# Four attention layers, most with gated experts, over a batch of four

A Trainium2 kernel in raw Bass, and a series of changes to it. Each change is traced through the code, then its result is given.

Each engine has its own instruction stream. The four compute engines run the four layers in turn, looping over the 4 batch elements with `Fori`; `sync` joins layers 2 and 3. The activations stay on chip in `x_all`, are updated in place by `residual`, and are stored once at the end. `Jobs` hands out PSUM banks round robin: the tensor engine fills a bank and raises one semaphore, and the named engine empties it and raises another. `Attention` staggers score, maximum, exponential, transpose and product steps across engines with counted waits, and layer 2 splits its queries and keys into three bf16 parts that pass through DRAM into `stack`. At the end of each iteration the other engines in the loop drain and raise `fin`, and `pool` clears the per-iteration semaphores before releasing them through a `go` semaphore.

## The inputs

The reference program's inputs, by name, type and shape:

~~~text
L0_attn_x: float32 [4, 512, 128]
L0_attn_Wk: float32 [128, 128]
L0_attn_Wq: float32 [128, 128]
L0_attn_Wv: float32 [128, 128]
L0_attn_Wa: float32 [128, 128]
L0_attn_Wb: float32 [128, 128]
L0_ffn_Wg: float32 [128, 8]
L0_ffn_We: float32 [8, 128, 128]
L0_ffn_be: float32 [8, 128]
L1_attn_Wq: float32 [128, 1024]
L1_attn_Wk: float32 [128, 1024]
L1_attn_Wv: float32 [128, 1024]
L1_attn_Wo: float32 [1024, 128]
L1_attn_bo: float32 [128]
L1_ffn_router_W: float32 [128, 15]
L1_ffn_router_b: float32 [15]
L1_ffn_sW1: float32 [128, 128]
L1_ffn_sb1: float32 [128]
L1_ffn_sW2: float32 [128, 128]
L1_ffn_sb2: float32 [128]
L1_ffn_eW1: float32 [15, 128, 128]
L1_ffn_eb1: float32 [15, 128]
L1_ffn_eW2: float32 [15, 128, 128]
L1_ffn_eb2: float32 [15, 128]
L2_attn_Wk: float32 [128, 128]
L2_attn_Wq: float32 [128, 128]
L2_attn_Wv: float32 [128, 128]
L2_attn_Wo: float32 [128, 128]
L2_attn_bo: float32 [128]
L2_attn_kln_g: float32 [8]
L2_attn_kln_b: float32 [8]
L2_attn_qln_g: float32 [8]
L2_attn_qln_b: float32 [8]
L2_ffn_Wq: float32 [4, 128, 128]
L2_ffn_bq: float32 [4, 128]
L2_ffn_Wk: float32 [4, 128, 128]
L2_ffn_bk: float32 [4, 128]
L2_ffn_Wv: float32 [4, 128, 128]
L2_ffn_bv: float32 [4, 128]
L2_ffn_Wg1: float32 [128, 128]
L2_ffn_bg1: float32 [128]
L2_ffn_Wg2: float32 [128, 4]
L2_ffn_bg2: float32 [4]
L2_ffn_Wo: float32 [128, 128]
L2_ffn_bo: float32 [128]
L3_attn_Wq: float32 [128, 128]
L3_attn_Wk: float32 [128, 128]
L3_attn_Wv: float32 [128, 128]
L3_attn_Wo: float32 [128, 128]
L3_attn_b_o: float32 [128]
L3_attn_rel_k_emb: float32 [65, 8]
L3_attn_rel_v_emb: float32 [65, 8]
L3_ffn_up: float32 [8, 256, 128]
L3_ffn_gate: float32 [8, 256, 128]
L3_ffn_down: float32 [8, 128, 256]
L3_ffn_router: float32 [8, 128]
L3_ffn_w_up_s: float32 [256, 128]
L3_ffn_w_gate_s: float32 [256, 128]
L3_ffn_w_down_s: float32 [128, 256]
~~~

## The kernel

This version passes the check below. Parts that the changes do not touch are left out, as marked.

~~~python
import concourse.bass as bass
from concourse import mybir
from contextlib import ExitStack
import numpy as np
B, S, D = 4, 512, 128
NTT = S // 128
EPS = 1e-5
L1_HEADS, L1_DH = 16, 64
HEADS, DH = 16, 8
L1_EXPERTS = 16
L0_EXPERTS = 8
L3_EXPERTS, L3_HID = 9, 256
MAX_REL = 32
BAND = 127
WIN = 96
A_ROW = 224
GROW = 32
NPARTS = 3
STACK = NPARTS * NPARTS * DH
NEG = -1e30
class Steps:
    def __init__(self, eng, sem):
        self.eng, self.sem, self.n = eng, sem, 0
    def add(self, ins):
        ins.then_inc(self.sem, 1)
        self.n += 1
    def settle(self):
        self.eng.wait_ge(self.sem, self.n)
class Jobs:
    def __init__(self, banks, filled, emptied, jobs):
        self.banks, self.filled, self.emptied = banks, filled, emptied
        self.names = [n for n, _ in jobs]
        self.engines = [e for _, e in jobs]
    def bank(self, name):
        return self.banks[self.names.index(name) % len(self.banks)]
    def n_filled(self, name):
        return self.names.index(name) + 1
    def n_emptied(self, j):
        return self.emptied[self.engines[j]], self.engines[:j + 1].count(self.engines[j])
    def wait_free(self, pe, name):
        j = self.names.index(name) - len(self.banks)
        if j >= 0:
            pe.wait_ge(*self.n_emptied(j))
    def wait_filled(self, eng, name):
        eng.wait_ge(self.filled, self.n_filled(name))
    def wait_emptied(self, eng, name):
        eng.wait_ge(*self.n_emptied(self.names.index(name)))
    def wait_all_free(self, pe):
        for e in sorted(set(self.engines)):
            pe.wait_ge(self.emptied[e], self.engines.count(e))
def build(nc, T, out):
    f32, bf16 = mybir.dt.float32, mybir.dt.bfloat16
    ALU, ACT, AX = mybir.AluOpType, mybir.ActivationFunctionType, mybir.AxisListType
    ctx = ExitStack()
    with ctx:
        def sb(name, shape, dt=f32):
            return ctx.enter_context(nc.sbuf_tensor(name, shape, dt))
# ... lines 58 to 92 left out
        def ps(name):
            return ctx.enter_context(nc.psum_tensor(name, [128, 512], f32))
        bank_s = [ps(f"bank_s{i}") for i in range(3)]
        bank_t = [ps(f"bank_t{i}") for i in range(2)]
        bank_v = ps("bank_v")
        bank_m = [ps(f"bank_m{i}") for i in range(2)]
        bank_o = bank_m[1]
        score_banks = bank_s + bank_m[0:1]
        kept = {}
        for n in ("loaded", "w0", "w1", "w2", "w3", "consts", "stored", "go0", "go1", "go2", "go3",
                  "causal_set", "q1_zeroed", "stack_zeroed", "v_set", "zeroed", "half_set", "v3_set"):
            kept[n] = ctx.enter_context(nc.semaphore(n))
        s_esent = [ctx.enter_context(nc.semaphore(f"s_esent{i}")) for i in range(2)]
        s_askew = [ctx.enter_context(nc.semaphore(f"s_askew{i}")) for i in range(2)]
        SENT, SKEWED = 16 * 4 * NTT // 2, 16 * HEADS // 2
        cleared = {}
        def sem(name):
            cleared[name] = ctx.enter_context(nc.semaphore(name))
            return cleared[name]
# ... lines 112 to 137 left out
        def iterations(eng, go):
            return eng.Fori(0, B)
        def meet(eng, go, b):
            eng.drain().then_inc(fin, 1)
            eng.wait_ge(go, b + 1)
        def meet_sync(sp, go, b):
            meet(sp, go, b)
            sp.sem_inc(s_resumed, 1)
            sp.wait_ge(s_resumed, 1)
        def meet_and_clear(pool, go, b, others=4):
            pool.drain()
            pool.wait_ge(fin, others)
            pool.sem_clear(clear_range)
            pool.drain().then_inc(go, 1)
            pool.wait_ge(go, b + 1)
        def x_of(b):
            return x_all[:, bass.ds(b, 1), :, :].rearrange("p b t d -> p (b t) d")
        def flat(t3):
            return t3.rearrange("p t d -> p (t d)")
        def bank3(bank):
            return bank[:, :].rearrange("p (t d) -> p t d", t=NTT)
# ... lines 159 to 170 left out
        def inverse_deviation(pool):
            pool.wait_ge(s_var, NTT)
            pool.tensor_scalar(ln_rs[:, :], ln_mv[:, :, 1], EPS, None, ALU.add).then_inc(s_pool, 1)
            pool.wait_ge(s_pool, 1)
            pool.tensor_tensor(ln_rs[:, :], ln_rs[:, :], minus_half[:, 0:1].to_broadcast([128, NTT]), ALU.pow
                               ).then_inc(s_rstd, 1)
        def turn_xn(pe, A):
            for t in range(NTT):
                pe.wait_ge(s_xn, t + 1)
                last = pe.transpose(A.bank("X")[:, t * 128:(t + 1) * 128], xn[:, t, :], ident[:, :])
            last.then_inc(A.filled, 1)
        def evac(eng, A, name, dst, src=None, scale=None):
            A.wait_filled(eng, name)
            src = A.bank(name)[:, :] if src is None else src
            if eng is nc.scalar or A.engines[A.names.index(name)] == "act":
                ins = nc.scalar.activation(dst, src, ACT.Copy, scale=1.0 if scale is None else scale)
            elif scale is None:
                ins = nc.vector.tensor_copy(dst, src)
            else:
                ins = nc.vector.tensor_scalar(dst, src, scale, None, ALU.mult)
            ins.then_inc(A.emptied[A.engines[A.names.index(name)]], 1)
        def project(pe, A, name, w, rhs, n=S):
            A.wait_free(pe, name)
            pe.matmul(A.bank(name)[:, 0:n], w, rhs, start=True, stop=True).then_inc(A.filled, 1)
        def token_products(pe, A, name, rhs, width, lhs=None, bias=None):
            A.wait_free(pe, name)
# ... lines 197 to 219 left out
        def shifted(dve, d, logits, T_, E):
            d.add(dve.tensor_reduce(red[:, 0:T_], logits, AX.X, ALU.max))
            d.settle()
            dve.tensor_tensor(ex[:, 0:T_, 0:E], logits, red[:, 0:T_].unsqueeze(2).to_broadcast([128, T_, E]),
                              ALU.subtract).then_inc(s_lgsub, 1)
        def exp_logits(act, T_, E):
            act.wait_ge(s_lgsub, 1)
            act.activation(ex[:, 0:T_, 0:E], ex[:, 0:T_, 0:E], ACT.Exp).then_inc(s_exp, 1)
        def gates(dve, d, T_, E, of_all):
            d.settle()
# ... lines 230 to 238 left out
        def gated(dve, F, e, first=0):
            F.wait_filled(dve, f"Y{e}")
            if e - 1 - first > 0:
                dve.wait_ge(s_acc, e - 1 - first)
            dst = acc[:, :, :] if e < first else tmp[:, e % 2]
            dve.tensor_tensor(dst, bank3(F.bank(f"Y{e}")), gate[:, :, e:e + 1].to_broadcast([128, NTT, D]),
                              ALU.mult).then_inc(F.emptied["dve"], 1)
        def add_up(pool, F, es, base):
            for i, e in enumerate(es):
                F.wait_emptied(pool, f"Y{e}")
                if i:
                    pool.wait_ge(s_acc, i)
                elif base is not None:
                    F.wait_emptied(pool, base)
                pool.tensor_tensor(acc[:, :, :], acc[:, :, :], tmp[:, e % 2], ALU.add).then_inc(s_acc, 1)
        def silu_tanh(act, n):
            act.wait_ge(s_acc, n)
            act.activation(flat(tmp[:, 0]), acc_f, ACT.Tanh, scale=0.5).then_inc(s_e1, 1)
        def silu(dve, d):
            dve.wait_ge(s_e1, 1)
            dve.scalar_tensor_tensor(acc_f, flat(tmp[:, 0]), 1.0, acc_f, ALU.add, ALU.mult).then_inc(s_silu, 1)
            dve.wait_ge(s_silu, 1)
        def residual(dve, d, b, src):
            d.add(dve.scalar_tensor_tensor(tmp[:, 1], src, 0.5, acc[:, :, :], ALU.mult, ALU.mult))
            d.settle()
            x = x_of(b)
            dve.tensor_tensor(x, x, tmp[:, 1], ALU.add).then_inc(s_final, 1)
        class Attention:
            LAG = 3
            def __init__(self, which, per_group, R, scores, pv, wo, blocks=lambda k: NTT, heads=HEADS):
                self.s = att[which]
                self.heads, self.per_group, self.R = heads, per_group, R
                self.scores, self.pv_products, self.wo, self.blocks = scores, pv, wo, blocks
                self.nt = heads * NTT
                self.groups = heads // per_group
                self.per = per_group * NTT
                self.steps = self.nt + 10
            def wait_copied(self, eng, k):
                eng.wait_ge(self.s["ev_dve" if k % 2 == 0 else "ev_act"], k // 2 + 1)
            def at(self, tau, after):
                g, r = divmod(tau - after - self.LAG - (self.per - 1), self.per)
                return g if r == 0 and 0 <= g < self.groups else None
            def copy_tile(self, eng, k):
                h, i = divmod(k, NTT)
# ... lines 283 to 290 left out
                else:
                    nc.scalar.activation(dst, src, ACT.Copy).then_inc(self.s["ev_act"], 1)
            def spread_sums(self, pe, g, bank):
                rows = 128 // self.per_group
                for i in range(NTT):
                    for m in range(self.per_group):
                        k = (self.per_group * g + m) * NTT + i
                        last = pe.matmul(bank[rows * m:rows * m + rows, i * 128:(i + 1) * 128],
                                         rowsum[:, k:k + 1].to_broadcast([128, rows]), ident[:, :],
                                         start=True, stop=True, skip_group_check=True)
                return last
            def pe(self, pe):
                s = self.s
                for tau in range(self.steps):
                    if tau < self.nt:
                        if tau >= 4:
                            pe.wait_ge(s["exped"], tau - 3)
                        self.scores(pe, tau, score_banks[tau % 4]).then_inc(s["scored"], 1)
                    k = tau - self.LAG
                    if 0 <= k < self.nt:
                        pe.wait_ge(s["exped"], k + 1)
                        if k >= 2:
                            self.wait_copied(pe, k - 2)
                        for j in range(self.blocks(k)):
                            last = pe.transpose(bank_t[k % 2][:, j * 128:(j + 1) * 128],
                                                prob[:, k % 3, j * 128:(j + 1) * 128], ident[:, :])
                        last.then_inc(s["turned"], 1)
                    g = self.at(tau, 1)
                    if g is not None:
                        self.wait_copied(pe, self.per * (g + 1) - 1)
                        self.wait_copied(pe, self.per * (g + 1) - 2)
                        if g >= 1:
                            self.R.wait_emptied(pe, f"R{g - 1}")
                        self.pv_products(pe, g).then_inc(s["pv"], 1)
                    g = self.at(tau, 3)
                    if g is not None:
                        pe.wait_ge(s["inverted"], g + 1)
                        pe.wait_ge(s["craw"], g + 1)
                        self.spread_sums(pe, g, self.R.bank(f"R{g}")).then_inc(self.R.filled, 1)
                    g = self.at(tau, 5)
                    if g is not None:
                        self.R.wait_emptied(pe, f"R{g}")
                        for t in range(NTT):
                            last = pe.matmul(bank_o[:, t * 128:(t + 1) * 128], ctx_n[:, g % 2, t * 128:(t + 1) * 128],
# ... lines 335 to 337 left out
            def act(self, act):
                s = self.s
                for tau in range(self.steps):
                    if tau < self.nt:
                        act.wait_ge(s["maxed"], tau + 1)
                        if tau >= 3:
                            act.wait_ge(s["turned"], tau - 2)
                        n = self.blocks(tau) * 128
                        act.activation(prob[:, tau % 3, 0:n], score_banks[tau % 4][:, 0:n], ACT.Exp,
                                       bias=negmax[:, tau:tau + 1], accum_out=rowsum[:, tau:tau + 1]
                                       ).then_inc(s["exped"], 1)
                    k = tau - self.LAG
                    if 0 <= k < self.nt and k % 2 == 1:
                        self.copy_tile(act, k)
                    g = self.at(tau, 2)
                    if g is not None:
                        act.wait_ge(s["pv"], g + 1)
                        if g >= 1:
                            self.R.wait_emptied(act, f"R{g - 1}")
                        act.activation(ctx_raw[:, :], bank_v[:, :], ACT.Copy).then_inc(s["craw"], 1)
            def dve(self, dve):
                s = self.s
                for tau in range(self.steps):
                    if tau < self.nt:
                        dve.wait_ge(s["scored"], tau + 1)
                        n = self.blocks(tau) * 128
                        dve.tensor_reduce(negmax[:, tau:tau + 1], score_banks[tau % 4][:, 0:n], AX.X, ALU.max,
                                          negate=True).then_inc(s["maxed"], 1)
                    k = tau - self.LAG
                    if 0 <= k < self.nt and k % 2 == 0:
                        self.copy_tile(dve, k)
                    g = self.at(tau, 1)
                    if g is not None:
                        cols = rowsum[:, g * self.per:(g + 1) * self.per]
                        dve.wait_ge(s["exped"], (g + 1) * self.per)
                        dve.reciprocal(cols, cols).then_inc(s["inverted"], 1)
                    g = self.at(tau, 4)
                    if g is not None:
                        dve.wait_ge(s["craw"], g + 1)
                        self.R.wait_filled(dve, f"R{g}")
                        if g >= 2:
# ... lines 379 to 405 left out
        def loads_sync(sp):
            sp.dma_start(x_all[:, :, :, :].rearrange("p b t d -> p (b t) d"),
                         T["x"].rearrange("b (t p) d -> p (b t) d", p=128)).then_inc(kept["loaded"], 16)
            for n in ("ident", "causal", "tri", "ones_row"):
                dst = {"ident": ident, "causal": causal_f, "tri": tri, "ones_row": ones_row}[n]
                sp.dma_start(dst[tuple(slice(None) for _ in dst.shape)], T[n]).then_inc(kept["consts"], 16)
            for key, spec in (("w0", spec0), ("w1", spec1), ("w2", spec2)):
                for n, _ in spec:
                    sp.dma_start(w[n], T[n]).then_inc(kept[key], 16)
        def wait_weights(eng, key, n):
            eng.wait_ge(kept[key], 16 * n)
# ... lines 417 to 424 left out
        def l0_scores(pe, k, bank):
            return pe.matmul(bank[:, :], q0[:, k * 128:(k + 1) * 128], ak0, start=True, stop=True)
        def l0_attention():
            return Attention(0, 1, None, l0_scores, None, None, heads=1)
        def layer0_tensor(pe):
            wait_weights(pe, "consts", 4)
            wait_weights(pe, "w0", len(spec0))
            with iterations(pe, 0) as b:
                A, F, M = L0A(), L0F(), l0_attention()
# ... lines 434 to 456 left out
                for tau in range(NTT + 2):
                    if tau < NTT:
                        if tau >= 3:
                            pe.wait_ge(s["exped"], tau - 2)
                        l0_scores(pe, tau, bank_s[tau % 3]).then_inc(s["scored"], 1)
                    k = tau - 2
                    if k >= 0:
                        pe.wait_ge(s["exped"], k + 1)
                        if k >= 2:
                            M.wait_copied(pe, k - 2)
# ... lines 467 to 478 left out
        def layer0_scalar(act):
            wait_weights(act, "consts", 4)
            with iterations(act, 0) as b:
                A, F, M = L0A(), L0F(), l0_attention()
# ... lines 483 to 488 left out
                for tau in range(NTT + 2):
                    if tau < NTT:
# ... lines 491 to 493 left out
                        act.activation(prob[:, tau % 3, :], bank_s[tau % 3][:, :], ACT.Exp,
                                       bias=negmax[:, tau:tau + 1], accum_out=rowsum[:, tau:tau + 1]
                                       ).then_inc(s["exped"], 1)
                    if tau >= 2 and tau % 2 == 1:
                        M.copy_tile(act, tau - 2)
                silu_tanh(act, L0_EXPERTS)
                meet(act, kept["go0"], b)
        def layer0_vector(dve):
            wait_weights(dve, "loaded", 1)
            wait_weights(dve, "consts", 4)
            dve.tensor_copy(ident_b[:, :], ident[:, :])
            dve.tensor_copy(causal_b[:, :], causal_f[:, :]).then_inc(kept["causal_set"], 1)
            with iterations(dve, 0) as b:
                A, F, M = L0A(), L0F(), l0_attention()
                d = Steps(dve, s_dve)
                layer_norm(dve, b, d)
                E = L0_EXPERTS
# ... lines 511 to 523 left out
                for tau in range(NTT + 2):
                    if tau < NTT:
                        dve.wait_ge(s["scored"], tau + 1)
                        dve.tensor_reduce(negmax[:, tau:tau + 1], bank_s[tau % 3][:, :], AX.X, ALU.max,
                                          negate=True).then_inc(s["maxed"], 1)
                    if tau >= 2 and tau % 2 == 0:
                        M.copy_tile(dve, tau - 2)
                silu(dve, d)
                dve.wait_ge(s["pv"], 1)
                dve.wait_ge(s["exped"], NTT)
                d.add(dve.reciprocal(rowsum[:, 0:NTT], rowsum[:, 0:NTT]))
                d.settle()
# ... lines 536 to 540 left out
        def layer0_gpsimd(pool):
            pool.memset(minus_half[:, :], -0.5).then_inc(kept["half_set"], 1)
            pool.wait_ge(kept["half_set"], 1)
            with iterations(pool, 0) as b:
                F = L0F()
                inverse_deviation(pool)
                add_up(pool, F, range(L0_EXPERTS), "B")
                meet_and_clear(pool, kept["go0"], b, others=3)
        QK1 = [f"{m}{c}" for c in range(8) for m in "QK"]
        L1A = lambda: Jobs(bank_m, a_fill, {"act": a_act, "dve": a_dve},
                           [("X", "act"), ("LG", "dve")]
                           + [(n, "act" if n[0] == "Q" else "dve") for n in QK1]
                           + [(f"V{t}{i}", "dve" if i else "act") for t in range(NTT) for i in range(2)]
                           + [("GT", "dve")])
        L1F = lambda: Jobs(bank_s + bank_t, f_fill, {"act": f_act, "dve": f_dve},
                           [("B", "dve"), ("H0", "act")]
                           + [j for e in range(L1_EXPERTS)
                              for j in ([(f"H{e + 1}", "act")] if e + 1 < L1_EXPERTS else []) + [(f"Y{e}", "dve")]])
        L1R = lambda: Jobs([bank_v], r_fill, {"dve": r_dve}, [(f"R{g}", "dve") for g in range(8)])
        q1 = arena_f[:, 0:16 * S].rearrange("p (h s) -> p h s", h=L1_HEADS)
        k1 = arena_f[:, 16 * S:24 * S].rearrange("p (c s) -> p c s", c=8)
        v1 = arena_f[:, 24 * S:32 * S].rearrange("p (t n) -> p t n", t=NTT)
        hid = pt[:, 0]
        def l1_scores(pe, k, bank):
            h, i = divmod(k, NTT)
            return pe.matmul(bank[:, :], q1[:, h, i * 128:(i + 1) * 128], k1[:, h // 2, :], start=True, stop=True)
        def l1_pv(pe, g):
            for j in range(NTT):
                for m in range(2):
                    h = 2 * g + m
                    last = pe.matmul(bank_v[64 * m:64 * m + 64, :], v1[:, j, h * 64:(h + 1) * 64], pt[:, h % 4, j, :],
                                     start=(j == 0), stop=(j == NTT - 1), skip_group_check=True)
            return last
        def l1_attention():
            return Attention(0, 2, L1R(), l1_scores, l1_pv, w["w1_o"])
        def layer1_tensor(pe):
            wait_weights(pe, "w1", len(spec1))
            with iterations(pe, 1) as b:
                A, F, M = L1A(), L1F(), l1_attention()
# ... lines 580 to 611 left out
                meet(pe, kept["go1"], b)
        def layer1_scalar(act):
            wait_weights(act, "w1", len(spec1))
            with iterations(act, 1) as b:
                A, F, M = L1A(), L1F(), l1_attention()
                evac(act, A, "X", xnT[:, :])
                act.wait_ge(kept["q1_zeroed"], 1)
                for n in QK1:
                    if n[0] == "Q":
                        A.wait_filled(act, n)
                        for m in range(2):
                            rows = slice(64 * m, 64 * m + 64)
                            last = act.activation(q1[rows, 2 * int(n[1:]) + m, :], A.bank(n)[rows, :], ACT.Copy,
                                                  scale=L1_DH ** -0.5)
                        last.then_inc(a_act, 1)
                    if n == "Q1":
                        exp_logits(act, NTT, 15)
                for t in range(NTT):
                    evac(act, A, f"V{t}0", v1[:, t, 0:512])
                for e in range(L1_EXPERTS):
                    if e >= 4:
# ... lines 633 to 639 left out
        def layer1_vector(dve):
            with iterations(dve, 1) as b:
                A, F, M = L1A(), L1F(), l1_attention()
                d = Steps(dve, s_dve)
                layer_norm(dve, b, d)
                E = 15
# ... lines 646 to 662 left out
                silu(dve, d)
                M.dve(dve)
                dve.wait_ge(M.s["projected"], M.groups + 1)
                residual(dve, d, b, bank3(bank_o))
                meet(dve, kept["go1"], b)
        def layer1_gpsimd(pool):
            pool.memset(arena_f[:, 0:16 * S], 0.0).then_inc(kept["q1_zeroed"], 1)
            with iterations(pool, 1) as b:
                inverse_deviation(pool)
                add_up(pool, L1F(), range(L1_EXPERTS), "B")
                meet_and_clear(pool, kept["go1"], b, others=3)
        scratch = nc.dram_tensor("qk_parts", (4, NPARTS, 2, 128, S), bf16).ap()
        def stack(slot):
            return arena[:, slot * HEADS * S:(slot + 1) * HEADS * S].rearrange("p (h s) -> p h s", h=HEADS)
        def send_parts(sp, version, parts, ready, n, stored):
            sp.wait_ge(ready, n)
            sp.dma_start(scratch[version].rearrange("a q p s -> p (a q) s"), parts).then_inc(stored, 16)
        def fetch_stack(sp, version, which, slot, is_query, done):
            for s_ in range(NPARTS * NPARTS):
                part = s_ // NPARTS if is_query else s_ % NPARTS
                sp.dma_start(stack(slot)[s_ * DH:(s_ + 1) * DH],
                             scratch[version, part, which].rearrange("(h d) s -> d h s", d=DH)).then_inc(done, 16)
        N_FETCH = 16 * NPARTS * NPARTS
        class Split:
            def __init__(self, number, whole, parts):
                self.n, self.whole, self.parts = number, whole, parts
            def act(self, act):
                for i in range(2):
                    if i:
                        act.wait_ge(s_rest, 2 * self.n + 1)
                    act.activation(self.parts[:, i], self.whole, ACT.Copy).then_inc(s_round, 1)
            def dve(self, dve):
                for i in range(2):
                    dve.wait_ge(s_round, 2 * self.n + i + 1)
                    if i:
                        dve.wait_ge(s_rest, 2 * self.n + 1)
                    dst = self.parts[:, 2] if i else self.whole
                    dve.tensor_tensor(dst, self.whole, self.parts[:, i], ALU.subtract).then_inc(s_rest, 1)
        def part_view(words):
            return words.bitcast(bf16).rearrange("p (a n) -> p a n", a=NPARTS)
        L2A = lambda: Jobs(bank_m, a_fill, {"act": a_act, "dve": a_dve},
                           [("X", "act"), ("P1", "dve"), ("QK0", "dve"), ("QK1", "act"), ("P2", "dve"), ("VA", "act"),
                            ("WT", "dve"), ("FQ", "dve"), ("FK", "dve"), ("FV", "act"), ("QT", "act"), ("KT", "act")])
        L2R = lambda i: Jobs([bank_v], (r_fill, r2_fill)[i], {"dve": (r_dve, r2_dve)[i]},
                             [(f"R{g}", "dve") for g in range(4)])
        heads_qk = pt_f[:, 0:1024]
        heads_sq = pt_f[:, 1024:2048]
        whole2 = [pt_f[:, 2048:3072], pt_f[:, 3072:4096]]
        parts2 = [part_view(pt_f[:, 4096:5632]), part_view(pt_f[:, 5632:7168])]
        mixed_w = pt_f[:, 7168:7552]
# ... lines 713 to 716 left out
        def stacked_scores(first_slot, causal):
            def scores(pe, k, bank):
                h, i = divmod(k, NTT)
                n = (i + 1) * 128 if causal else S
                last = pe.matmul(bank[:, 0:n], stack(first_slot)[:, h, i * 128:(i + 1) * 128],
                                 stack(first_slot + 1)[:, h, 0:n], start=True, stop=not causal)
                if causal:
                    last = pe.matmul(bank[:, i * 128:n], ident_b[:, :], causal_b[:, :], start=False, stop=True)
                return last
            return scores
        def group_pv(causal):
            def pv(pe, g):
                for j in range(NTT):
                    c = j * 128 if causal else 0
                    for m in range(4):
                        last = pe.matmul(bank_v[GROW * m:GROW * (m + 1), c:S], v_pad[:, j, 4 * g + m, :],
                                         pt[:, m, j, c:S], start=(j == 0), stop=(j == NTT - 1),
                                         skip_group_check=True)
                return last
            return pv
        def l2_attention(i):
            return Attention(i, 4, L2R(i), stacked_scores(2 * i, i == 1), group_pv(i == 1),
                             w["w2_fo"] if i == 0 else w["w2_o"],
                             blocks=(lambda k: k % NTT + 1) if i == 1 else (lambda k: NTT))
        def layer2_tensor(pe):
            wait_weights(pe, "w2", len(spec2))
            pe.wait_ge(kept["v_set"], 2)
            pe.wait_ge(kept["causal_set"], 1)
            with iterations(pe, 2) as b:
                A = L2A()
# ... lines 747 to 787 left out
        def layer2_scalar(act):
            wait_weights(act, "w2", len(spec2))
            with iterations(act, 2) as b:
                A = L2A()
# ... lines 792 to 797 left out
                Split(0, whole2[0], parts2[0]).act(act)
                act.wait_ge(kept["v_set"], 2)
                act_copy = A.bank("FV")[:, :].rearrange("p (t h d) -> p t h d", t=NTT, h=HEADS)
                A.wait_filled(act, "FV")
                act.activation(v_pad[:, :, :, 0:DH], act_copy, ACT.Copy).then_inc(A.emptied["act"], 1)
                evac(act, A, "QT", whole2[1][:, 0:S])
                evac(act, A, "KT", whole2[1][:, S:2 * S])
                A.wait_emptied(act, "KT")
                Split(1, whole2[1], parts2[1]).act(act)
                for i in range(2):
# ... lines 808 to 810 left out
                    if i == 0:
                        act.wait_ge(s_taken, 1)
                        act.activation(flat(tmp[:, 0]), acc_f, ACT.Tanh, scale=0.5).then_inc(s_e1, 1)
                meet(act, kept["go2"], b)
        def layer2_vector(dve):
            wait_weights(dve, "w2", len(spec2))
            scale2 = float(D) ** -0.25
            dve.tensor_scalar(ln_scaled, w["w2_ln"], scale2, None, ALU.mult).then_inc(kept["causal_set"], 1)
            dve.wait_ge(kept["causal_set"], 2)
            with iterations(dve, 2) as b:
                A = L2A()
                d = Steps(dve, s_dve)
                layer_norm(dve, b, d)
                A.wait_emptied(dve, "X")
# ... lines 825 to 898 left out
                silu(dve, d)
                l2_attention(1).dve(dve)
                dve.wait_ge(att[1]["projected"], 4)
                residual(dve, d, b, bank3(bank_o))
                meet(dve, kept["go2"], b)
        def layer2_gpsimd(pool):
            for p in (64, 96):
                pool.memset(arena[p:p + 32, :], 0.0).then_inc(kept["stack_zeroed"], 1)
            pool.wait_ge(kept["stack_zeroed"], 2)
            pool.memset(v_pad[:, :, :, :].rearrange("p a b c -> p (a b c)"), 0.0).then_inc(kept["v_set"], 1)
            pool.wait_ge(kept["v_set"], 1)
            pool.memset(v_pad[:, :, :, DH:DH + 1].rearrange("p a b c -> p (a b) c"), 1.0).then_inc(kept["v_set"], 1)
            with iterations(pool, 2) as b:
                inverse_deviation(pool)
                pool.wait_ge(s_hvar, 1)
                pool.tensor_tensor(h_var, h_var, minus_half[:, 0:1].to_broadcast([128, 128]), ALU.pow
                                   ).then_inc(s_hrstd, 1)
                pool.wait_ge(att[0]["pv"], 4)
                L2A().wait_emptied(pool, "VA")
                pool.tensor_copy(v_pad[:, :, :, 0:DH], va[:, :, :].rearrange("p t (h d) -> p t h d", h=HEADS)
                                 ).then_inc(s_again, 1)
                meet_and_clear(pool, kept["go2"], b)
        def load_weights(sp, spec, views, sem_):
            for n, _ in spec:
                sp.dma_start(views[n], T[n]).then_inc(sem_, 16)
        def layer2_sync(sp):
            sp.wait_ge(kept["go1"], B)
            load_weights(sp, [(n, None) for n in W3B], {n: late_views[n] for n in W3B}, kept["w3"])
            sp.wait_ge(kept["stack_zeroed"], 2)
            with iterations(sp, 2) as b:
                for i in range(2):
                    send_parts(sp, i, parts2[i].rearrange("p a (q s) -> p (a q) s", q=2), s_rest, 2 * i + 2, s_sent)
                    sp.wait_ge(s_sent, 16 * (i + 1))
                    fetch_stack(sp, i, 0, 2 * i, True, s_stacked[i])
                    fetch_stack(sp, i, 1, 2 * i + 1, False, s_stacked[i])
                meet_sync(sp, kept["go2"], b)
        E_ROW = HEADS * BAND
        A_SLOT = 32 + 128 * A_ROW
        offset_scores = nc.dram_tensor("offset_scores", (S, HEADS, BAND), f32)
        skewed = nc.dram_tensor("skewed_probs", (2, NTT, A_SLOT), f32)
# ... lines 939 to 964 left out
        def window(i, c):
            w0 = i * 128 + 32 * c - 32
            return max(0, w0), min(S, w0 + WIN), max(0, w0) - w0
        class OffsetAttention(Attention):
            def __init__(self, b):
                self.b = b
                super().__init__(0, 4, L3R(), None, None, w3b["w3_o"])
                self.steps = self.nt + 18
            def pe(self, pe):
                s = self.s
                for tau in range(self.steps):
                    if tau < self.nt:
                        h, i = divmod(tau, NTT)
                        if tau >= 3:
                            pe.wait_ge(s["exped"], tau - 2)
                        if i == 0:
                            pe.wait_ge(s_near[h % 2], 64 * (h // 2 + 1))
                        bank = offset_banks[tau % 3]
                        for c in range(4):
# ... lines 984 to 990 left out
                            last = pe.matmul(bank[rows, lo:hi], ident[:, rows], near[:, h % 2, i, at:at + hi - lo],
                                             start=False, stop=True, skip_group_check=True)
                        last.then_inc(s["scored"], 1)
                    k = tau - self.LAG
                    if 0 <= k < self.nt:
                        pe.wait_ge(s["exped"], k + 1)
                        if k >= 2:
                            self.wait_copied(pe, k - 2)
# ... lines 999 to 1030 left out
                    if g is not None:
                        pe.wait_ge(s["inverted"], g + 1)
                        pe.wait_ge(s["craw"], g + 1)
                        self.spread_sums(pe, g, self.R.bank(f"R{g}")).then_inc(self.R.filled, 1)
                    g = self.at(tau, 12)
# ... lines 1036 to 1051 left out
            def act(self, act):
                s = self.s
                for tau in range(self.steps):
                    if tau < self.nt:
# ... lines 1056 to 1059 left out
                        act.activation(prob[:, tau % 3, :], offset_banks[tau % 3][:, :], ACT.Exp,
                                       bias=negmax[:, tau:tau + 1], accum_out=rowsum[:, tau:tau + 1]
                                       ).then_inc(s["exped"], 1)
                    k = tau - self.LAG
                    if 0 <= k < self.nt and k % 2 == 1:
                        self.copy_tile(act, k)
                    g = self.at(tau, 8)
                    if g is not None:
                        act.wait_ge(s_band, g + 1)
                        if g >= 1:
                            act.wait_ge(s_numer, g)
                        act.activation(ctx_raw[:, :], bank_v[:, :], ACT.Copy).then_inc(s["craw"], 1)
                    g = self.at(tau, 10)
                    if g is not None:
                        if g >= 1:
                            act.wait_ge(s_normal, g)
                        self.R.wait_filled(act, f"R{g}")
                        act.activation(sums_sb, self.R.bank(f"R{g}")[:, :], ACT.Copy).then_inc(r_act, 1)
            def dve(self, dve):
                s = self.s
                for tau in range(self.steps):
                    if tau < self.nt:
                        dve.wait_ge(s["scored"], tau + 1)
                        dve.tensor_reduce(negmax[:, tau:tau + 1], offset_banks[tau % 3][:, :], AX.X, ALU.max,
                                          negate=True).then_inc(s["maxed"], 1)
                    k = tau - self.LAG
                    if 0 <= k < self.nt and k % 2 == 0:
                        self.copy_tile(dve, k)
                    g = self.at(tau, 1)
                    if g is not None:
                        cols = rowsum[:, g * self.per:(g + 1) * self.per]
                        dve.wait_ge(s["exped"], (g + 1) * self.per)
                        dve.reciprocal(cols, cols).then_inc(s["inverted"], 1)
                    h, r = divmod(tau - 12, NTT)
# ... lines 1094 to 1102 left out
                    if g is not None:
                        dve.wait_ge(s_numer, g + 1)
                        self.R.wait_emptied(dve, f"R{g}")
                        if g >= 2:
                            dve.wait_ge(s["projected"], g - 1)
                        dve.tensor_tensor(ctx_n[:, g % 2, :], bank_v[:, :], sums_sb, ALU.mult).then_inc(s_normal, 1)
            def pool(self, pool):
                s = self.s
                for tau in range(self.steps):
# ... lines 1112 to 1121 left out
                    if g is not None:
                        pool.wait_ge(s["craw"], g + 1)
                        if g >= 1:
                            pool.wait_ge(s_numer, g)
# ... lines 1126 to 1128 left out
            def sync(self, sp):
                s = self.s
                def load_near(h):
                    for c in range(4):
                        src = bass.AP(offset_scores, 32 * c * E_ROW + h * BAND + 31,
                                      [[E_ROW - 1, 32], [128 * E_ROW, NTT], [1, WIN]])
                        sp.dma_start(near[32 * c:32 * c + 32, h % 2], src).then_inc(s_near[h % 2], 16)
                load_near(0)
                load_near(1)
                for k in range(self.nt):
                    h, i = divmod(k, NTT)
                    if h >= 2 and i == 0:
                        sp.wait_ge(s_aturned, h - 1)
                    sp.wait_ge(s["exped"], k + 1)
                    lo, hi = max(0, i * 128 - 32), min(S, i * 128 + 160)
                    dst = bass.AP(skewed, ((h % 2) * NTT + i) * A_SLOT + 32 + lo - (i * 128 - 32),
                                  [[A_ROW, 128], [1, hi - lo]])
                    sp.dma_start(dst, prob[:, k % 3, lo:hi]).then_inc(s_written[k % 3], 16)
                    if i == NTT - 1 and h + 2 < HEADS:
                        sp.wait_ge(s["scored"], k + 1)
                        load_near(h + 2)
        def layer3_tensor(pe):
            wait_weights(pe, "w3", N_W3)
            pe.wait_ge(kept["v3_set"], 17)
            with iterations(pe, 3) as b:
                A, F = L3A(), L3F()
# ... lines 1155 to 1187 left out
        def layer3_scalar(act):
            wait_weights(act, "w3", N_W3)
            act.wait_ge(kept["v3_set"], 17)
            with iterations(act, 3) as b:
                A, F = L3A(), L3F()
                evac(act, A, "X", xnT[:, :])
                A.wait_filled(act, "Q")
                act.activation(q_kept, A.bank("Q")[:, :], ACT.Copy, scale=DH ** -0.5).then_inc(s_qkept, 1)
                evac(act, A, "Q", whole3[0][:, 0:S], scale=DH ** -0.5)
                A.wait_filled(act, "V")
                act.activation(v_pad[:, :, :, 0:DH], A.bank("V")[:, :].rearrange("p (t h d) -> p t h d", t=NTT, h=HEADS),
                               ACT.Copy).then_inc(a_act, 1)
                A.wait_emptied(act, "Q")
                A.wait_emptied(act, "K")
# ... lines 1202 to 1208 left out
                for n in range(2 * L3_EXPERTS):
                    name = f"G{n // 2}{n % 2}"
                    F.wait_filled(act, name)
                    if n >= 2:
                        F.wait_emptied(act, f"G{(n - 2) // 2}{n % 2}")
                    act.activation(tanh3[:, n % 2], F.bank(name)[:, :], ACT.Tanh, scale=0.5).then_inc(s_tanh, 1)
                silu_tanh(act, L3_EXPERTS - 1)
                act.wait_ge(s_sent, 32)
                OffsetAttention(b).act(act)
                meet(act, kept["go3"], b)
        def layer3_vector(dve):
            wait_weights(dve, "w3", N_W3)
            with iterations(dve, 3) as b:
                A, F, M = L3A(), L3F(), OffsetAttention(b)
# ... lines 1223 to 1264 left out
        def layer3_gpsimd(pool):
            flat_v = v_pad[:, :, :, :].rearrange("p a b c -> p (a b c)")
            pool.memset(flat_v, 0.0).then_inc(kept["v3_set"], 1)
            pool.wait_ge(kept["v3_set"], 1)
            zeros = 2 * NTT * A_SLOT // 128
            pool.dma_start(bass.AP(skewed, 0, [[zeros, 128], [1, zeros]]), flat_v[:, 0:zeros]
                           ).then_inc(kept["zeroed"], 16)
            pool.wait_ge(kept["zeroed"], 16)
            for j in range(NTT):
                for a in range(4):
                    u = DH + 4 * j + a
                    pool.memset(v_pad[32 * a:32 * a + 32, j, :, u:u + 1], 1.0).then_inc(kept["v3_set"], 1)
            pool.wait_ge(kept["v3_set"], 17)
            with iterations(pool, 3) as b:
                A, F = L3A(), L3F()
# ... lines 1280 to 1291 left out
        def layer3_sync(sp):
            load_weights(sp, spec3a, w3a, kept["w3"])
            sp.wait_ge(kept["zeroed"], 16)
            with iterations(sp, 3) as b:
                for i in range(2):
# ... lines 1297 to 1304 left out
        def output_sync(sp):
            sp.dma_start(out.rearrange("b (t p) d -> p (b t) d", p=128),
                         x_all[:, :, :, :].rearrange("p b t d -> p (b t) d")).then_inc(kept["stored"], 16)
            sp.wait_ge(kept["stored"], 16)
        @block.sync
        def _(sp):
            loads_sync(sp)
            layer2_sync(sp)
            layer3_sync(sp)
            output_sync(sp)
        @block.tensor
        def _(pe):
            layer0_tensor(pe)
            layer1_tensor(pe)
            layer2_tensor(pe)
            layer3_tensor(pe)
        @block.vector
        def _(dve):
            layer0_vector(dve)
            layer1_vector(dve)
            layer2_vector(dve)
            layer3_vector(dve)
        @block.scalar
        def _(act):
            layer0_scalar(act)
            layer1_scalar(act)
            layer2_scalar(act)
            layer3_scalar(act)
        @block.gpsimd
        def _(pool):
            layer0_gpsimd(pool)
            layer1_gpsimd(pool)
            layer2_gpsimd(pool)
            layer3_gpsimd(pool)
def laid_out(i):
# ... lines 1340 to 1342 left out
    T = {"x": a["L0_attn_x"]}
# ... lines 1344 to 1360 left out
    def padded_out(wo, bo):
        p = np.zeros((4, GROW, 4, 128), f)
        p[:, 0:DH] = wo.reshape(4, 4, DH, 128).transpose(1, 2, 0, 3)
        p[0, DH, 0] = bo
        return p.reshape(128, 4, 128)
# ... lines 1366 to 1387 left out
    T["w3_relk"] = c(np.stack([np.tile(rk[0], HEADS), np.tile(rk[2 * MAX_REL], HEADS)], 1))
# ... lines 1389 to 1415 left out
def kernel(**inputs):
# ... lines 1417 to 1420 left out
    T = {n: nc.dram_tensor(f"in_{n}", v.shape, mybir.dt.from_np(v.dtype), kind="ExternalInput").ap()
         for n, v in arrays.items()}
    out = nc.dram_tensor("out_x", (B, S, D), mybir.dt.float32, kind="ExternalOutput").ap()
# ... lines 1424 to 1427 left out
~~~

## The check

Each version is built for the chip and then run in the instruction-level simulator with its race detector on. The run must end, and the outputs must be finite and agree with the reference within bounds. A version can fail by a data race (a PSUM bank conflict among them), a semaphore race, a deadlock, NaN or inf, wrong values, a read of memory that it has not written, or a refusal by the build. The simulator fills memory that was never written with NaN and refuses most reads of bytes that still belong to an earlier tile.

## Change 1, to the kernel above

~~~diff
--- before.py
+++ after.py
@@ -815,6 +815,7 @@
         def layer2_vector(dve):
             wait_weights(dve, "w2", len(spec2))
             scale2 = float(D) ** -0.25
+            dve.memset(arena_f[64:128, 16 * S:32 * S], 0.0).then_inc(kept["stack_zeroed"], 1)
             dve.tensor_scalar(ln_scaled, w["w2_ln"], scale2, None, ALU.mult).then_inc(kept["causal_set"], 1)
             dve.wait_ge(kept["causal_set"], 2)
             with iterations(dve, 2) as b:
@@ -902,9 +903,8 @@
                 residual(dve, d, b, bank3(bank_o))
                 meet(dve, kept["go2"], b)
         def layer2_gpsimd(pool):
-            for p in (64, 96):
-                pool.memset(arena[p:p + 32, :], 0.0).then_inc(kept["stack_zeroed"], 1)
-            pool.wait_ge(kept["stack_zeroed"], 2)
+            pool.memset(arena_f[64:128, 0:16 * S], 0.0).then_inc(kept["stack_zeroed"], 1)
+            pool.wait_ge(kept["stack_zeroed"], 1)
             pool.memset(v_pad[:, :, :, :].rearrange("p a b c -> p (a b c)"), 0.0).then_inc(kept["v_set"], 1)
             pool.wait_ge(kept["v_set"], 1)
             pool.memset(v_pad[:, :, :, DH:DH + 1].rearrange("p a b c -> p (a b) c"), 1.0).then_inc(kept["v_set"], 1)
~~~

The zeroing of partitions 64 to 127 of the arena before layer 2 is split by columns between one memset on `dve` and one on `pool`, both raising `stack_zeroed`. Two things are to be checked: whether the two memsets together cover every byte that the two replaced memsets zeroed, and whether each wait on `stack_zeroed` guarantees the memsets that the work behind it depends on, whichever engine increments first.

`arena_f[64:128, 0:16 * S]` spans fp32 columns 0 to 8191 and `arena_f[64:128, 16 * S:32 * S]` spans 8192 to 16383, 65536 bytes a partition in all. The slots that layer 2 reads, `stack(0)` to `stack(3)`, are 4 * 16 * 512 bf16 elements, also 65536 bytes. The halves meet without a gap, so every stack byte on partitions 64 to 127 is still zeroed.

`stack_zeroed` now gets one increment from `dve` and one from `pool`. After layer 1, `dve` waits for `w2` before its memset and `pool` starts its own directly, so either may end first. `sp.wait_ge(kept["stack_zeroed"], 2)` takes the total and therefore both memsets, whatever their order.

`pool.wait_ge(kept["stack_zeroed"], 1)` takes one of two. It can pass on the `dve` increment while the Pool memset in front of it is still writing, so the count does not say which memset ended: a semaphore race. The Pool memsets behind it write `v_pad`, and the fetches wait for 2; the check's rule on waits is broken.

Verdict: it fails with a semaphore race.

Result: the version failed with a semaphore race.

~~~text
SemaphoreRace: Pool (I-8256) waits for semaphore $113 stack_zeroed >= 1, which can be met by DVE (I-5428) (incremented it to 1) and also by Pool (I-8254) (incremented it to 2): on hardware the wait may pass after either.
~~~

## Change 2, to the kernel above

~~~diff
--- before.py
+++ after.py
@@ -563,7 +563,9 @@
         hid = pt[:, 0]
         def l1_scores(pe, k, bank):
             h, i = divmod(k, NTT)
-            return pe.matmul(bank[:, :], q1[:, h, i * 128:(i + 1) * 128], k1[:, h // 2, :], start=True, stop=True)
+            p = 64 * (h % 2)
+            return pe.matmul(bank[:, :], q1[p:p + 64, h // 2, i * 128:(i + 1) * 128], k1[p:p + 64, h // 2, :],
+                             start=True, stop=True)
         def l1_pv(pe, g):
             for j in range(NTT):
                 for m in range(2):
@@ -615,15 +617,9 @@
             with iterations(act, 1) as b:
                 A, F, M = L1A(), L1F(), l1_attention()
                 evac(act, A, "X", xnT[:, :])
-                act.wait_ge(kept["q1_zeroed"], 1)
                 for n in QK1:
                     if n[0] == "Q":
-                        A.wait_filled(act, n)
-                        for m in range(2):
-                            rows = slice(64 * m, 64 * m + 64)
-                            last = act.activation(q1[rows, 2 * int(n[1:]) + m, :], A.bank(n)[rows, :], ACT.Copy,
-                                                  scale=L1_DH ** -0.5)
-                        last.then_inc(a_act, 1)
+                        evac(act, A, n, q1[:, int(n[1:]), :], scale=L1_DH ** -0.5)
                     if n == "Q1":
                         exp_logits(act, NTT, 15)
                 for t in range(NTT):
~~~

Layer 1 stores two query heads per `q1` chunk, and `l1_scores` contracts over one head's 64 partitions; `layer1_scalar` evacuates each Q bank whole and no longer waits on `q1_zeroed`. Two things are to be checked: whether the `q1` and `k1` slices in `l1_scores` hold the same head on the same partitions, and whether the remaining memset in `layer1_gpsimd` completes before `evac` first writes `q1`.

The replaced loop copied rows 64m to 64m + 63 of bank `Q{c}` to head 2c + m, so the bank holds two heads, one per half. `evac` copies all 128 rows to `q1[:, c, :]` with the same scale and one `a_act` increment per job. Head h then sits in chunk h // 2 from partition 64 * (h % 2). The kernel above multiplied those rows by the same rows of `k1[:, h // 2, :]`, and zeros by the rest. The new slices take these 64 rows from both operands and drop only products with zero.

The memset stands on `pool` before the loop. Behind it, `inverse_deviation` writes `ln_rs` on all 128 partitions and raises `s_rstd`. The Trainium skill (GPSIMD Engine Reference) states that a core starts an instruction once it has finished its share of the previous one, so this completion implies the whole memset. The normalization needs `ln_rs` to make `xn`; `turn_xn` waits for `s_xn`, the Q jobs use the transposed result, and `evac` waits for their fill. The zeros land first, once, before any image's `q1`.

Verdict: it passes the check.

Result: the version passed the check.

## Change 3, on top of change 2

~~~diff
--- before.py
+++ after.py
@@ -100,7 +100,7 @@
         score_banks = bank_s + bank_m[0:1]
         kept = {}
         for n in ("loaded", "w0", "w1", "w2", "w3", "consts", "stored", "go0", "go1", "go2", "go3",
-                  "causal_set", "q1_zeroed", "stack_zeroed", "v_set", "zeroed", "half_set", "v3_set"):
+                  "causal_set", "v_set", "zeroed", "half_set", "v3_set"):
             kept[n] = ctx.enter_context(nc.semaphore(n))
         s_esent = [ctx.enter_context(nc.semaphore(f"s_esent{i}")) for i in range(2)]
         s_askew = [ctx.enter_context(nc.semaphore(f"s_askew{i}")) for i in range(2)]
@@ -557,9 +557,9 @@
                            + [j for e in range(L1_EXPERTS)
                               for j in ([(f"H{e + 1}", "act")] if e + 1 < L1_EXPERTS else []) + [(f"Y{e}", "dve")]])
         L1R = lambda: Jobs([bank_v], r_fill, {"dve": r_dve}, [(f"R{g}", "dve") for g in range(8)])
-        q1 = arena_f[:, 0:16 * S].rearrange("p (h s) -> p h s", h=L1_HEADS)
-        k1 = arena_f[:, 16 * S:24 * S].rearrange("p (c s) -> p c s", c=8)
-        v1 = arena_f[:, 24 * S:32 * S].rearrange("p (t n) -> p t n", t=NTT)
+        q1 = arena_f[:, 0:8 * S].rearrange("p (c s) -> p c s", c=8)
+        k1 = arena_f[:, 8 * S:16 * S].rearrange("p (c s) -> p c s", c=8)
+        v1 = arena_f[:, 16 * S:24 * S].rearrange("p (t n) -> p t n", t=NTT)
         hid = pt[:, 0]
         def l1_scores(pe, k, bank):
             h, i = divmod(k, NTT)
@@ -662,14 +662,13 @@
                 residual(dve, d, b, bank3(bank_o))
                 meet(dve, kept["go1"], b)
         def layer1_gpsimd(pool):
-            pool.memset(arena_f[:, 0:16 * S], 0.0).then_inc(kept["q1_zeroed"], 1)
             with iterations(pool, 1) as b:
                 inverse_deviation(pool)
                 add_up(pool, L1F(), range(L1_EXPERTS), "B")
                 meet_and_clear(pool, kept["go1"], b, others=3)
         scratch = nc.dram_tensor("qk_parts", (4, NPARTS, 2, 128, S), bf16).ap()
         def stack(slot):
-            return arena[:, slot * HEADS * S:(slot + 1) * HEADS * S].rearrange("p (h s) -> p h s", h=HEADS)
+            return arena[0:STACK, slot * HEADS * S:(slot + 1) * HEADS * S].rearrange("p (h s) -> p h s", h=HEADS)
         def send_parts(sp, version, parts, ready, n, stored):
             sp.wait_ge(ready, n)
             sp.dma_start(scratch[version].rearrange("a q p s -> p (a q) s"), parts).then_inc(stored, 16)
@@ -898,9 +897,6 @@
                 residual(dve, d, b, bank3(bank_o))
                 meet(dve, kept["go2"], b)
         def layer2_gpsimd(pool):
-            for p in (64, 96):
-                pool.memset(arena[p:p + 32, :], 0.0).then_inc(kept["stack_zeroed"], 1)
-            pool.wait_ge(kept["stack_zeroed"], 2)
             pool.memset(v_pad[:, :, :, :].rearrange("p a b c -> p (a b c)"), 0.0).then_inc(kept["v_set"], 1)
             pool.wait_ge(kept["v_set"], 1)
             pool.memset(v_pad[:, :, :, DH:DH + 1].rearrange("p a b c -> p (a b) c"), 1.0).then_inc(kept["v_set"], 1)
@@ -920,7 +916,6 @@
         def layer2_sync(sp):
             sp.wait_ge(kept["go1"], B)
             load_weights(sp, [(n, None) for n in W3B], {n: late_views[n] for n in W3B}, kept["w3"])
-            sp.wait_ge(kept["stack_zeroed"], 2)
             with iterations(sp, 2) as b:
                 for i in range(2):
                     send_parts(sp, i, parts2[i].rearrange("p a (q s) -> p (a q) s", q=2), s_rest, 2 * i + 2, s_sent)
~~~

The arena memsets of layers 1 and 2 and the semaphores `q1_zeroed` and `stack_zeroed` are removed, `q1`, `k1` and `v1` are packed into 24 * S columns, and `stack` is cut to `STACK` partitions. Two things are to be checked: whether `fetch_stack` writes every stack row that a score matmul reads, and whether its writes into `arena` stay ordered after layer 1's last reads there without the `stack_zeroed` wait.

`fetch_stack` runs `s_` from 0 to 8 and writes rows `s_ * DH` to `(s_ + 1) * DH`: rows 0 to 71, each for all 16 heads and 512 columns. `STACK` is 3 * 3 * 8 = 72, so `stacked_scores` contracts over exactly those rows. Slots 0 and 1 are fetched for i = 0 and slots 2 and 3 for i = 1, the pairs that `stacked_scores(2 * i, i == 1)` names. Rows 72 to 127 leave the contraction and need no zeros. In layer 1, `l1_scores` reads only rows that the Q and K jobs fill, and `q1`, `k1` and `v1` take three disjoint ranges of 8 * S columns.

`layer2_sync` still opens with `sp.wait_ge(kept["go1"], B)`, with B = 4. `pool` raises `go1` once per image, behind a wait for three `fin` increments, each attached to a drain. The Trainium skill (PSUM — Partial Sum Buffer) states that a drain waits for the engine to go fully idle, so the fourth increment follows PE's last read of `q1`, `k1` and `v1`. Every fetch stands behind that wait. The removed wait ordered the fetches after memsets that are gone too.

Verdict: it passes the check.

Result: the version passed the check.
